# Masked causal state-space convolution and ternary-weight gated feed-forward with residual

A Trainium2 kernel in raw Bass, and a series of changes to it. Each change is traced through the code, then its result is given.

The kernel builds a convolution kernel per head, stores it in `k_back`, and reads it back as Toeplitz blocks in `toep`. Each of the T tiles of 128 rows is transposed, convolved into `conv_ps`, masked by length, quantised, multiplied by ternary gate and up weights, squared and gated into `inter`, requantised, and multiplied by `down_t` into `down_ps`, after which the residual is added. The sync, tensor, scalar and vector engines each run their own `body(m, j, p, k)`: passes 0 and 1 and those from `T - 2` on are unrolled with `k` set, and the rest run in a hardware loop with `k` as `None`. In pass `m` the gate and up products belong to tile `m`, the down product to tile `m - 1`, and the transpose and convolution to tile `m + 2`. Explicit semaphores order all reuse of the eight PSUM banks and of the SBUF buffers between different engines, and the down weights are transposed by `turn_down(g)` and copied out by `down_copy(g)` during passes 0 and 1.

## The inputs

The reference program's inputs, by name, type and shape:

~~~text
x: float32 [64, 32, 512]
itok_B_8_3872: int32 [64]
L0_cond_log_dt: float32 [32]
L0_cond_C: float32 [32, 64, 2]
L0_cond_log_A_real: float32 [32, 64]
L0_cond_A_imag: float32 [32, 64]
L0_cond_D: float32 [32]
L0_ffn_w_gate: float32 [1376, 512]
L0_ffn_w_up: float32 [1376, 512]
L0_ffn_w_down: float32 [512, 1376]
L0_ffn_s_gate: float32 [1]
L0_ffn_s_up: float32 [1]
L0_ffn_s_down: float32 [1]
~~~

## The kernel

This version passes the check below. Parts that the changes do not touch are left out, as marked.

~~~python
from contextlib import ExitStack
import concourse.bass as bass
from concourse import mybir
P = 128
ALU = mybir.AluOpType
ACT = mybir.ActivationFunctionType
AX = mybir.AxisListType
BF16 = mybir.dt.bfloat16
F32 = mybir.dt.float32
I32 = mybir.dt.int32
ROUND = 1.5 * 2.0 ** 23
EPS = 1e-5
SQRT7 = 7.0 ** 0.5
LOG2E = 1.4426950408889634
LN2_HI, LN2_LO = 0.693145751953125, 1.42860677e-06
TWO_PI = (6.28125, 0.0019352436065673828, 6.3618434e-08)
HALF_PI = 1.5707963267948966
def adaln_ffn(nc, x, length, log_dt, C, log_A_real, A_imag, Dskip,
              w_gate, w_up, w_down, s_gate, s_up, s_down, out):
    B, H, L = x.shape
    N = log_A_real.shape[1]
    I = w_gate.shape[0]
    assert B * 2 == P and L == 4 * P and N * 2 == P and w_gate.shape[1] == L
    T = B * H // P
    KB = L // P
    IB = -(-I // P)
    IR = I - (IB - 1) * P
    HG = H // 2
    JB = 32
    JA = L // JB
    CH = [(0, 464), (464, 464), (928, I - 928)]
    NC = len(CH)
    IG = -(-IB // 2)
    SPLIT = 6
    IT_SPLIT = 6
    k_back = nc.dram_tensor("k_back", [H, L + P], F32, kind="Internal")
    with ExitStack() as ctx:
        def sb(name, shape, dt=F32):
            return ctx.enter_context(nc.sbuf_tensor(name, shape, dt))
        def psum(name):
            return ctx.enter_context(nc.psum_tensor(name, [P, 512], F32))
        def sem(name):
            return ctx.enter_context(nc.semaphore(name))
        gate_ps = [psum("gate_ps0"), psum("gate_ps1")]
        up_ps = [psum("up_ps0"), psum("up_ps1")]
        tr_act_ps = psum("tr_act_ps")
        tr_dve_ps = psum("tr_dve_ps")
        conv_ps = psum("conv_ps")
        down_ps = psum("down_ps")
        wt_ps = [up_ps[0], up_ps[1], gate_ps[0], gate_ps[1]]
        down_bank = [down_ps, down_ps, conv_ps, down_ps, conv_ps, down_ps]
        ident = sb("ident", [P, P])
        ident_bf = sb("ident_bf", [P, P], BF16)
        averaging = sb("averaging", [P, P])
        zeros = sb("zeros", [HG, P])
        round_col = sb("round_col", [P, 1])
        unround_col = sb("unround_col", [P, 1])
# ... lines 58 to 154 left out
        w_rounded = sem("w_rounded")
        w_tern = [sem(f"w_tern{m}") for m in range(2)]
        w_turned = sem("w_turned")
        w_copied = sem("w_copied")
        down_tern = [sem(f"down_tern{i}") for i in range(2)]
        down_turned = sem("down_turned")
        down_copied = sem("down_copied")
        xt_turned = sem("xt_turned")
        xt_copied = sem("xt_copied")
        conv_done = sem("conv_done")
        y_masked = sem("y_masked")
        y_summed = sem("y_summed")
        yscale_ready = sem("yscale_ready")
        y_rounded = sem("y_rounded")
        y_quant = sem("y_quant")
        q_turned = sem("q_turned")
        q_copied = sem("q_copied")
        gu_done = sem("gu_done")
        relu_done = sem("relu_done")
        g2_ready = sem("g2_ready")
        inter_ready = sem("inter_ready")
        inter_quant = sem("inter_quant")
        it_turned = sem("it_turned")
        it_act_copied = sem("it_act_copied")
        it_dve_copied = sem("it_dve_copied")
        down_done = sem("down_done")
        out_ready = sem("out_ready")
        def wait(eng, s, v):
            if not isinstance(v, int) or v > 0:
                eng.wait_ge(s, v)
        def weight_part(m, i):
            first, n = (SPLIT * P, I) if m == 2 else (SPLIT, IB)
            cut = slice(0, first) if i == 0 else slice(first, n)
            return (slice(None), slice(None), cut) if m == 2 else (slice(None), cut, slice(None))
        def rows(t, tile, half):
            return t[:, bass.ds(2 * tile + half, 1), :].rearrange("b h s -> b (h s)")
        FIRST, LOOP0, LOOP1, LAST = -2, 2, T - 2, T
        def iterations(eng, body, last=LAST):
            for m in range(0, LOOP0):
                body(m, m // 2, m % 2, m)
            with eng.Fori(LOOP0 // 2, LOOP1 // 2) as i:
                for p in range(2):
                    body(2 * i + p, i, p, None)
            for m in range(LOOP1, last + 1):
                body(m, m // 2, m % 2, m)
        PAR_LOADS, REST_LOADS = 5, 7
        K_EARLY = 4
        K_PARTS = [(0, 0, K_EARLY), (0, K_EARLY, HG), (1, 0, HG)]
        block = ctx.enter_context(nc.Block())
        @block.sync
        def _(sp):
            for dst, src in (
                (par_in[:, 0], log_A_real.rearrange("(g h) n -> h g n", g=2)),
                (par_in[:, 1], A_imag.rearrange("(g h) n -> h g n", g=2)),
                (c_in[:].rearrange("h g n c -> h g (n c)"), C.rearrange("(g h) n c -> h g (n c)", g=2)),
            ):
                sp.dma_start(dst, src).then_inc(par_loaded, 16)
            def load_x(tile, j, p):
                for half in range(2):
                    sp.dma_start(x_in[p][half * B:(half + 1) * B, :], rows(x, tile, half)).then_inc(x_loaded[p], 16)
            def load_inner(m, w):
                full = w[0:(IB - 1) * P, :].rearrange("(c p) k -> p c k", p=P)
                sp.dma_start(raw[m][:, 0:SPLIT, :], full[:, 0:SPLIT, :]).then_inc(w_loaded[m][0], 16)
                sp.dma_start(raw[m][:, SPLIT:IB - 1, :], full[:, SPLIT:, :]).then_inc(w_loaded[m][1], 16)
                sp.dma_start(raw[m][0:IR, IB - 1, :], w[(IB - 1) * P:I, :]).then_inc(w_loaded[m][1], 16)
            load_inner(0, w_gate)
            load_inner(1, w_up)
# ... lines 222 to 224 left out
            for i in range(2):
                s = weight_part(2, i)
                sp.dma_start(raw[2][s], down_rows[s]).then_inc(w_loaded[2][i], 16)
            sp.wait_ge(zeros_ready, 1)
            for g in range(2):
                heads = k_back.ap()[g * HG:(g + 1) * HG]
                sp.dma_start(heads[:, L:L + P], zeros[:]).then_inc(k_zeroed, 16)
            def load_toep(tile, p):
                src = bass.AP(k_back, (2 * tile) * (L + P), [[1, P], [L + P, 2], [1, L]])
                sp.dma_start(toep[p][:], src).then_inc(toep_loaded[p], 16)
            def store_k(i):
                g, h0, h1 = K_PARTS[i]
                sp.wait_ge(k_ready, i + 1)
                dst = k_back.ap()[g * HG + h0:g * HG + h1, 0:L].rearrange("h (a b) -> a h b", b=JB)
                sp.dma_start(dst, k_sb[32 * i:32 * i + JA, h0:h1, :]).then_inc(k_stored[i], 16)
            store_k(0)
            sp.wait_ge(k_zeroed, 32)
# ... lines 242 to 248 left out
            def body(m, j, p, k):
                n = m + 2
                if k is None or k < T - 2:
                    sp.wait_ge(xt_turned, n - 1)
                    load_x(n, j + 1, p)
                    sp.wait_ge(conv_done, n - 1)
                    load_toep(n, p)
                if k is None or k >= 2:
                    sp.wait_ge(out_ready, m - 1)
                    for half in range(2):
                        sp.dma_start(rows(out, m - 2, half), o_sb[p][half * B:(half + 1) * B, :]).then_inc(stored[p], 16)
                if k is None or k < T:
                    for half in range(2):
                        sp.dma_start(x_res[p][half * B:(half + 1) * B, :], rows(x, m, half)).then_inc(res_loaded[p], 16)
# ... lines 263 to 266 left out
        def _(pool):
            nc.gpsimd.memset(ident[:], 0.0).then_inc(pool_consts, 1)
            nc.gpsimd.iota(steps_i, pattern=[[1, L]], base=0, channel_multiplier=0).then_inc(pool_consts, 1)
            pool.wait_ge(pool_consts, 1)
            nc.gpsimd.affine_select(out=ident[:], in_=ident[:], compare_op=ALU.not_equal, fill=1.0, base=0,
                                    pattern=[[-1, P]], channel_multiplier=1).then_inc(pool_consts, 1)
            for dst, src in (
                (d_in[0:1], Dskip[0:HG].rearrange("(a h) -> a h", a=1)),
                (d_in[N:N + 1], Dskip[HG:H].rearrange("(a h) -> a h", a=1)),
                (len_i[0:B], length.rearrange("(b a) -> b a", a=1)),
                (len_i[B:P], length.rearrange("(b a) -> b a", a=1)),
                (scl[:, 0:1], bass.AP(s_gate.tensor, 0, [[0, P], [1, 1]])),
                (scl[:, 1:2], bass.AP(s_up.tensor, 0, [[0, P], [1, 1]])),
                (scl[:, 2:3], bass.AP(s_down.tensor, 0, [[0, P], [1, 1]])),
            ):
                pool.dma_start(dst, src).then_inc(rest_loaded, 16)
            def weight_round(m, i):
                pool.wait_ge(winv_ready, m + 1)
                s = weight_part(m, i)
                nc.gpsimd.tensor_scalar(raw[m][s], raw[m][s], winv[:, m:m + 1], ROUND,
                                        ALU.mult, ALU.add).then_inc(w_rounded, 1)
            def weight_unround(m, i):
                pool.wait_ge(w_rounded, 5)
                s = weight_part(m, i)
                nc.gpsimd.tensor_scalar(tern[m][s], raw[m][s], 1.0, -ROUND,
                                        ALU.mult, ALU.add).then_inc(down_tern[i], 1)
            weight_round(0, 0)
            steps_done = [0]
            def step(ins):
                ins.then_inc(pool_step, 1)
                steps_done[0] += 1
                pool.wait_ge(pool_step, steps_done[0])
            def both(a):
                return a.broadcast_to([P, 2, HG])
            tt = nc.gpsimd.tensor_tensor
            pool.wait_ge(cs_inputs, 1)
            w = f[:, :, 0:HG, 1]
            tt(c1[:], w, both(par[:, 2:3]), ALU.mult)
            step(tt(c2[:], w, both(par[:, 3:4]), ALU.mult))
            tt(cs[:, 0], c1[:, 0], c2[:, 1], ALU.subtract)
            step(tt(cs[:, 1], c1[:, 1], c2[:, 0], ALU.add))
            tt(c1[:], cs[:], both(avec[:, 0:1]), ALU.mult)
            step(tt(c2[:], cs[:], both(avec[:, 1:2]), ALU.mult))
            tt(cs[:, 0], c1[:, 0], c2[:, 1], ALU.add)
            step(tt(cs[:, 1], c1[:, 1], c2[:, 0], ALU.subtract))
            tt(cs[:], cs[:], both(inv_a2[:, 2:3]), ALU.mult).then_inc(cs_ready, 1)
            weight_round(0, 1)
            for i in range(2):
                weight_round(1, i)
            weight_round(2, 1)
            weight_unround(2, 1)
        @block.tensor
        def _(pe):
# ... lines 320 to 325 left out
            def mean(m):
                pe.wait_ge(w_summed, 2 * (m + 1))
                wait(pe, winv_ready, m)
                for i in range(2):
                    mm = pe.matmul(down_ps[:, m:m + 1], averaging[:], wsum[:, m, i:i + 1],
                                   start=(i == 0), stop=(i == 1))
                mm.then_inc(w_mean_ps, 1)
            def xt(n, j, p):
                pe.wait_ge(x_loaded[p], 32 * (j + 1))
                wait(pe, xt_copied, n)
                wait(pe, it_act_copied, n - 2)
                for i in range(KB):
                    mm = pe.transpose(tr_act_ps[:, i * P:(i + 1) * P], x_in[p][:, i * P:(i + 1) * P], ident[:])
                mm.then_inc(xt_turned, 1)
            def conv(n, j, p):
                pe.wait_ge(xt_copied, n + 1)
                pe.wait_ge(toep_loaded[p], 16 * (j + 1))
                wait(pe, y_masked, n)
                for i in range(KB):
                    for half in range(2):
                        mm = pe.matmul(conv_ps[half * B:(half + 1) * B, 0:L - i * P],
                                       x_t[:, i, half * B:(half + 1) * B], toep[p][:, half, i * P:L],
                                       start=(i == 0), stop=(i == KB - 1))
                mm.then_inc(conv_done, 1)
            def qt(n):
                pe.wait_ge(y_quant, n + 1)
                wait(pe, q_copied, n)
                wait(pe, it_dve_copied, n - 1)
                for i in range(KB):
                    mm = pe.transpose(tr_dve_ps[:, i * P // 2:(i + 1) * P // 2].bitcast(BF16),
                                      y_q[:, i * P:(i + 1) * P], ident_bf[:])
                mm.then_inc(q_turned, 1)
            def turn_inner(m, g0, groups):
                for g in groups:
                    k = g0 + g
                    pe.wait_ge(w_tern[m], 1 if 2 * g + 2 <= SPLIT else 2)
                    wait(pe, w_copied, k - 3)
                    bank = wt_ps[k % 4][:].bitcast(BF16).rearrange("p (k c) -> p k c", k=KB)
                    for c in range(2 * g, min(2 * g + 2, IB)):
                        r = P if c < IB - 1 else IR
                        o = (c - 2 * g) * P
                        for i in range(KB):
                            mm = pe.transpose(bank[:, i, o:o + r], tern[m][0:r, c, i * P:(i + 1) * P],
                                              ident_bf[0:r, 0:r])
                    mm.then_inc(w_turned, 1)
            def turn_down(g):
                pe.wait_ge(down_tern[0 if 2 * g + 2 <= SPLIT else 1], 1)
                earlier = [h for h in range(g) if down_bank[h] is down_bank[g]]
                if earlier:
                    pe.wait_ge(down_copied, earlier[-1] + 1)
                if down_bank[g] is conv_ps:
                    pe.wait_ge(y_masked, 3)
                bank = down_bank[g][:].bitcast(BF16).rearrange("p (c o) -> p c o", c=2)
                for c in range(2 * g, min(2 * g + 2, IB)):
                    r = P if c < IB - 1 else IR
                    for i in range(KB):
                        mm = pe.transpose(bank[0:r, c - 2 * g, i * P:(i + 1) * P],
                                          tern[2][:, i, c * P:c * P + r], ident_bf[:])
                mm.then_inc(down_turned, 1)
            def keep_clock(n):
                for _ in range(n):
                    pe.matmul(conv_ps[:], ident_bf[:], steps[:, 0:L // 2].bitcast(BF16), start=True, stop=True)
            mean(0)
            pe.wait_ge(ident_ready, 1)
# ... lines 390 to 395 left out
            def k_head(i, h):
                g = K_PARTS[i][0]
                one, rows_g = slice(g * N, g * N + 1), slice(g * N, (g + 1) * N)
                dst = tr_dve_ps[32 * i:32 * i + JA, h * JB:(h + 1) * JB]
                pe.matmul(dst, d_sel[one, :], d_row[one, h], start=True, stop=False)
                pe.matmul(dst, ka[rows_g, 0, h], kb1[rows_g, h], start=False, stop=False)
                return pe.matmul(dst, ka[rows_g, 1, h], f[rows_g, 1, h, 0:JB], start=False, stop=True)
            for h in range(K_EARLY):
                mm = k_head(0, h)
# ... lines 405 to 418 left out
            qt(0)
            pe.wait_ge(w_copied, 2 * IG)
            def products(m, p, c):
                c0, cn = CH[c]
                bank = (NC * p + c) % 2
                pe.wait_ge(q_copied, m + 1)
                wait(pe, relu_done, NC * m + c - 1)
                wait(pe, inter_ready, NC * m + c - 1)
                for i in range(KB):
                    pe.matmul(gate_ps[bank][:, 0:cn], q_t[p][:, i, :], gate_t[:, i, c0:c0 + cn],
                              start=(i == 0), stop=(i == KB - 1))
                    mm = pe.matmul(up_ps[bank][:, 0:cn], q_t[p][:, i, :], up_t[:, i, c0:c0 + cn],
                                   start=(i == 0), stop=(i == KB - 1))
                mm.then_inc(gu_done, 1)
            def turn_inter(m, k):
                pe.wait_ge(inter_quant, m)
                pe.wait_ge(xt_copied, m + 2 if k is None else min(k + 2, T))
                for c in range(IT_SPLIT):
                    mm = pe.transpose(tr_act_ps[:, c * P // 2:(c + 1) * P // 2].bitcast(BF16),
                                      inter_q[:, c * P:(c + 1) * P], ident_bf[:])
                mm.then_inc(it_turned, 1)
                pe.wait_ge(q_copied, m + 1 if k is None else min(k + 1, T))
                for c in range(IT_SPLIT, IB):
                    r = P if c < IB - 1 else IR
                    o = (c - IT_SPLIT) * P // 2
                    mm = pe.transpose(tr_dve_ps[0:r, o:o + P // 2].bitcast(BF16),
                                      inter_q[:, c * P:c * P + r], ident_bf[:])
                mm.then_inc(it_turned, 1)
            def down(m, k):
                pe.wait_ge(it_act_copied, m)
                if k == 1:
                    pe.wait_ge(down_copied, IG)
                wait(pe, out_ready, m - 1)
                for c in range(IB):
                    if c == IT_SPLIT:
                        pe.wait_ge(it_dve_copied, m)
                    r = P if c < IB - 1 else IR
                    mm = pe.matmul(down_ps[:], i_t[0:r, c, :], down_t[0:r, c, :],
                                   start=(c == 0), stop=(c == IB - 1))
                mm.then_inc(down_done, 1)
            def body(m, j, p, k):
                if k is None or k < T:
                    products(m, p, 0)
                if k == 0:
                    mean(2)
                if k == 1:
                    turn_down(1)
                if k is None or k >= 1:
                    turn_inter(m, k)
                if k is None or k < T:
                    products(m, p, 1)
                    if k == 1:
                        turn_down(2)
                        turn_down(3)
                    products(m, p, 2)
                    if k == 1:
                        turn_down(4)
                        turn_down(5)
                if k is None or k < T - 2:
                    xt(m + 2, j + 1, p)
                if k is None or k >= 1:
                    down(m, k)
                if k is None or k < T - 1:
                    qt(m + 1)
                if k is None or k < T - 2:
                    conv(m + 2, j + 1, p)
                if k == 0:
                    turn_down(0)
            iterations(pe, body)
        @block.scalar
        def _(act):
            def part(tensors, m, i):
                return tensors[m][weight_part(m, i)]
            def weight_sum(m, i):
                act.wait_ge(w_loaded[m][i], 16 if m == 2 or i == 0 else 32)
                nc.scalar.activation(part(tern, m, i), part(raw, m, i), ACT.Abs,
                                     accum_out=wsum[:, m, i:i + 1]).then_inc(w_summed, 1)
            def weight_tern(m, i):
                act.wait_ge(w_rounded, 2 * m + i + 1)
                nc.scalar.activation(part(tern, m, i), part(raw, m, i), ACT.Sign,
                                     bias=unround_col[:]).then_inc(w_tern[m], 1)
            def down_copy(g):
                act.wait_ge(down_turned, g + 1)
                c = 2 * g
                bank = down_bank[g][:].bitcast(BF16)
                if c < IB - 1:
                    dst, src = down_t[:, c:c + 2, :], bank.rearrange("p (c o) -> p c o", c=2)
                else:
                    dst, src = down_t[0:IR, c, :], bank[0:IR, 0:L]
                nc.scalar.activation(dst, src, ACT.Sign).then_inc(down_copied, 1)
            def xt_copy(n):
                act.wait_ge(xt_turned, n + 1)
                nc.scalar.copy(x_t[:].rearrange("p k t -> p (k t)"), tr_act_ps[:]).then_inc(xt_copied, 1)
            def y_sum(n, p):
                act.wait_ge(y_masked, n + 1)
                nc.scalar.activation(y_r[:], y[:], ACT.Abs, accum_out=ysum[p][:]).then_inc(y_summed, 1)
            def y_round(n):
                act.wait_ge(yscale_ready, n + 1)
                nc.scalar.activation(y_r[:], y[:], ACT.Identity, bias=round_col[:],
                                     scale=yscale[:]).then_inc(y_rounded, 1)
            for g in range(2):
                act.dma_start(ldt_in[:, g:g + 1],
                              log_dt[g * HG:(g + 1) * HG].rearrange("(h a) -> h a", a=1)).then_inc(par_loaded, 16)
            act.wait_ge(dve_consts, 1)
            weight_sum(0, 0)
            weight_sum(0, 1)
# ... lines 525 to 536 left out
            def body(m, j, p, k):
                def relu_square(c):
                    cn = CH[c][1]
                    bank = (NC * p + c) % 2
                    act.wait_ge(gu_done, NC * m + c + 1)
                    wait(act, inter_ready, NC * m + c - 1)
                    nc.scalar.activation(g2[bank][:, 0:cn], gate_ps[bank][:, 0:cn], ACT.Relu,
                                         scale=gu_scale[p][:, 0:1]).then_inc(relu_done, 1)
                    act.wait_ge(relu_done, NC * m + c + 1)
                    nc.scalar.activation(g2[bank][:, 0:cn], g2[bank][:, 0:cn],
                                         ACT.Square).then_inc(g2_ready, 1)
                if k is None or k < T:
                    act.wait_ge(yscale_ready, m + 1)
                    relu_square(0)
                if k == 1:
                    down_copy(1)
                if k is None or k < T - 1:
                    y_sum(m + 1, 1 - p)
                if k is None or k >= 1:
                    act.wait_ge(it_turned, 2 * m - 1)
                    nc.scalar.copy(i_t[:, 0:IT_SPLIT, :].rearrange("p c t -> p (c t)"),
                                   tr_act_ps[:, 0:IT_SPLIT * P // 2].bitcast(BF16)).then_inc(it_act_copied, 1)
                if k is None or k < T:
                    relu_square(1)
                if k == 1:
                    down_copy(2)
                if k is None or k < T - 1:
                    y_round(m + 1)
                if k == 1:
                    down_copy(3)
                if k is None or k < T:
                    relu_square(2)
                if k == 1:
                    down_copy(4)
                    down_copy(5)
                if k is None or k < T - 2:
                    xt_copy(m + 2)
                if k == 0:
                    down_copy(0)
            iterations(act, body)
        @block.vector
        def _(dve):
            v = nc.vector
            count = [0]
            def mark(ins):
                ins.then_inc(dve_step, 1)
                count[0] += 1
                return count[0]
            def after(n):
                dve.wait_ge(dve_step, n)
            def step(ins):
                after(mark(ins))
            v.memset(f[:, :, :, 0], 0.0)
            v.memset(round_col[:], ROUND)
            v.memset(unround_col[:], -ROUND)
            for m in range(2):
                v.memset(raw[m][IR:P, IB - 1, :], 0.0)
            v.memset(averaging[:], 1.0 / (I * L)).then_inc(dve_consts, 1)
            v.memset(zeros[:], 0.0).then_inc(zeros_ready, 1)
            v.memset(d_sel[:, 0:JA - 1], 0.0)
            v.memset(d_sel[:, JA - 1:JA], 1.0)
            v.memset(d_row[:], 0.0)
            dve.wait_ge(pool_consts, 3)
            v.tensor_copy(steps[:], steps_i)
            v.tensor_copy(ident_bf[:], ident[:]).then_inc(ident_ready, 1)
            dve.wait_ge(par_loaded, 16 * PAR_LOADS)
            v.tensor_copy(par_in[:, 2], c_in[:, :, :, 0])
            v.tensor_copy(par_in[:, 3], c_in[:, :, :, 1])
            v.tensor_copy(par_in[:, 4], ldt_in[:].rearrange("h (g a) -> h g a", a=1).broadcast_to([HG, 2, N])
                          ).then_inc(par_packed, 1)
            dve.wait_ge(par_turned, 1)
            v.tensor_copy(par[:].rearrange("p i h -> p (i h)"), tr_act_ps[:, 0:5 * HG]).then_inc(par_copied, 1)
            dve.wait_ge(par_copied, 1)
            FACT = [1.0]
            for d in range(1, 8):
# ... lines 612 to 716 left out
            v.scalar_tensor_tensor(out=f[:, 1, :, 1], in0=em[:], scalar=1.0, in1=tz[:, 1],
                                   op0=ALU.add, op1=ALU.mult).then_inc(cs_inputs, 1)
            dve.wait_ge(cs_inputs, 1)
            def double(k, n, heads):
                fr, fi = f[:, 0, 0:heads, 1:n + 1], f[:, 1, 0:heads, 1:n + 1]
# ... lines 722 to 732 left out
            def weight_mean(m, step=step):
                dve.wait_ge(w_mean_ps, m + 1)
                v.tensor_copy(wscale[:, m:m + 1], down_ps[:, m:m + 1])
                step(v.tensor_scalar(weps[:, m:m + 1], down_ps[:, m:m + 1], EPS, None, ALU.add))
                v.reciprocal(winv[:, m:m + 1], weps[:, m:m + 1]).then_inc(winv_ready, 1)
            k = 1
            while k < JB:
# ... lines 740 to 743 left out
                if k == JB:
                    weight_mean(1)
            dve.wait_ge(cs_ready, 1)
            csr, csi = (cs[:, c].rearrange("p (h a) -> p h a", a=1).broadcast_to([P, HG, JA]) for c in range(2))
            ar, ai = f[:, 0, HG:2 * HG, 0:JA], f[:, 1, HG:2 * HG, 0:JA]
# ... lines 749 to 752 left out
            v.tensor_tensor(ts[3], ai, csr, ALU.mult)
            dve.wait_ge(rest_loaded, 16 * REST_LOADS)
            for g in range(2):
                v.tensor_copy(d_row[g * N:g * N + 1, :, 0], d_in[g * N:g * N + 1, :])
            step(v.tensor_scalar(kb1[:], f[:, 0, 0:HG, 0:JB], 1.0, None, ALU.add))
            v.tensor_tensor(ka[:, 0, :, ::-1], ts[0], ts[1], ALU.subtract)
            v.scalar_tensor_tensor(out=ka[:, 1, :, ::-1], in0=ts[2], scalar=-1.0, in1=ts[3],
                                   op0=ALU.mult, op1=ALU.subtract).then_inc(tables_ready, 1)
            def weight_copy(m, g):
                k = m * IG + g
                dve.wait_ge(w_turned, k + 1)
                c0, c1 = 2 * g * P, min((2 * g + 2) * P, I)
                bank = wt_ps[k % 4][:].bitcast(BF16).rearrange("p (k c) -> p k c", k=KB)
                v.tensor_copy((gate_t, up_t)[m][:, :, c0:c1], bank[:, :, 0:c1 - c0]).then_inc(w_copied, 1)
            def y_mask(n):
                dve.wait_ge(conv_done, n + 1)
                v.scalar_tensor_tensor(out=y[:], in0=steps[:], scalar=lens[:], in1=conv_ps[:, ::-1],
                                       op0=ALU.is_lt, op1=ALU.mult).then_inc(y_masked, 1)
            def y_scale(n, p, step):
                dve.wait_ge(y_summed, n + 1)
                v.tensor_scalar(beta[p][:], ysum[p][:], 1.0 / L, None, ALU.mult)
                step(v.tensor_scalar(ybe[:], ysum[p][:], 1.0 / L, EPS, ALU.mult, ALU.add))
                step(v.reciprocal(yinv[:], ybe[:]))
                v.tensor_scalar(gu_scale[p][:], wscale[:, 0:2], beta[p][:], None, ALU.mult)
                v.tensor_scalar(yscale[:], yinv[:], SQRT7, None, ALU.mult).then_inc(yscale_ready, 1)
            def y_quantise(n):
                dve.wait_ge(y_rounded, n + 1)
                v.tensor_scalar(y_q[:], y_r[:], ROUND, -8.0, ALU.subtract, ALU.max).then_inc(y_quant, 1)
            def q_copy(n, p):
                dve.wait_ge(q_turned, n + 1)
                v.tensor_scalar(q_t[p][:].rearrange("p k t -> p (k t)"), tr_dve_ps[:, 0:L // 2].bitcast(BF16),
                                7.0, None, ALU.min).then_inc(q_copied, 1)
            def k_copy(i):
                g, h0, h1 = K_PARTS[i]
                dve.wait_ge(k_summed, min(i, 1) + 1)
                rows_i = slice(32 * i, 32 * i + JA)
                bank = tr_dve_ps[rows_i, :].rearrange("a (h b) -> a h b", b=JB)
                v.tensor_copy(k_sb[rows_i, h0:h1, :], bank[:, h0:h1, ::-1]).then_inc(k_ready, 1)
            weight_copy(0, 0)
            weight_copy(0, 1)
            k_copy(0)
            weight_copy(0, 2)
            v.tensor_copy(lens[:], len_i[:])
            step(v.tensor_tensor(wscale[:, 0:2], wscale[:, 0:2], scl[:, 0:2], ALU.mult))
            k_copy(1)
            k_copy(2)
            for g in range(3, IG):
                weight_copy(0, g)
            for g in range(2):
                weight_copy(1, g)
            y_mask(0)
            weight_copy(1, 2)
            y_scale(0, 0, step)
            weight_copy(1, 3)
            weight_copy(1, 4)
            y_quantise(0)
            weight_copy(1, 5)
            q_copy(0, 0)
            y_mask(1)
            STEPS = 7
            BEFORE = [count[0]]
            def body(m, j, p, k):
                done = [0]
                def step(ins):
                    ins.then_inc(dve_step, 1)
                    done[0] += 1
                    dve.wait_ge(dve_step, BEFORE[0] + done[0] if k is not None
                                else BEFORE[0] + STEPS * (m - LOOP0) + done[0])
                def gated(c):
                    c0, cn = CH[c]
                    bank = (NC * p + c) % 2
                    dve.wait_ge(g2_ready, NC * m + c + 1)
                    v.scalar_tensor_tensor(out=inter[:, c0:c0 + cn], in0=up_ps[bank][:, 0:cn],
                                           scalar=gu_scale[p][:, 1:2], in1=g2[bank][:, 0:cn],
                                           op0=ALU.mult, op1=ALU.mult).then_inc(inter_ready, 1)
                    dve.wait_ge(inter_ready, NC * m + c + 1)
                    return v.tensor_reduce(imax[:, c:c + 1], inter[:, c0:c0 + cn], AX.X, ALU.max,
                                           apply_absolute_value=True)
                if k == 0:
                    weight_mean(2, step)
                    dve.wait_ge(winv_ready, 3)
                    v.scalar_tensor_tensor(out=wscale_dn[:], in0=wscale[:, 2:3], scalar=1.0 / 127.0,
                                           in1=scl[:, 2:3], op0=ALU.mult, op1=ALU.mult)
                    s = weight_part(2, 0)
                    step(v.tensor_scalar(raw[2][s], raw[2][s], winv[:, 2:3], ROUND, ALU.mult, ALU.add))
                if k is None or 1 <= k < T:
                    dve.wait_ge(inter_quant, m)
                if k is None or k < T:
                    gated(0)
                if k is None or k < T - 1:
                    y_scale(m + 1, 1 - p, step)
                if k is None or k >= 1:
                    dve.wait_ge(it_turned, 2 * m)
                    nb = IB - 1 - IT_SPLIT
                    v.tensor_copy(i_t[:, IT_SPLIT:IB - 1, :].rearrange("p c t -> p (c t)"),
                                  tr_dve_ps[:, 0:nb * P // 2].bitcast(BF16))
                    v.tensor_copy(i_t[0:IR, IB - 1, :], tr_dve_ps[0:IR, nb * P // 2:(nb + 1) * P // 2].bitcast(BF16)
                                  ).then_inc(it_dve_copied, 1)
                if k is None or k < T:
                    gated(1)
                if k is None or k < T - 1:
                    y_quantise(m + 1)
                if k == 0:
                    v.tensor_scalar(tern[2][s], raw[2][s], ROUND, None, ALU.subtract).then_inc(down_tern[0], 1)
                if k is None or k < T:
                    step(gated(2))
                if k is None or k < T - 1:
                    q_copy(m + 1, 1 - p)
                if k is None or k < T:
                    step(v.tensor_reduce(gamma[:], imax[:], AX.X, ALU.max))
                    v.tensor_scalar(oscale[p][:], gamma[:], wscale_dn[:], None, ALU.mult)
                    step(v.tensor_scalar(gam127[:], gamma[:], EPS, 1.0 / 127.0, ALU.add, ALU.mult))
                    step(v.reciprocal(iscale[:], gam127[:]))
                    step(v.tensor_scalar(inter[:], inter[:], iscale[:], ROUND, ALU.mult, ALU.add))
                    v.tensor_scalar(inter_q[:], inter[:], ROUND, None, ALU.subtract).then_inc(inter_quant, 1)
                if k is None or k >= 1:
                    dve.wait_ge(down_done, m)
                    half = (m - 1) // 2 if k is not None else (j - 1 + p)
                    dve.wait_ge(res_loaded[1 - p], 32 * (half + 1))
                    if k is None or half > 0:
                        dve.wait_ge(stored[1 - p], 32 * half)
                    v.scalar_tensor_tensor(out=o_sb[1 - p][:], in0=down_ps[:], scalar=oscale[1 - p][:],
                                           in1=x_res[1 - p][:], op0=ALU.mult, op1=ALU.add).then_inc(out_ready, 1)
                if k is None or k < T - 2:
                    y_mask(m + 2)
                if k is not None:
                    BEFORE[0] += done[0]
                else:
                    assert done[0] == STEPS, done
                    if p == 1:
                        BEFORE[0] += STEPS * (LOOP1 - LOOP0)
            iterations(dve, body)
_INS = ['x', 'itok_B_8_3872', 'L0_cond_log_dt', 'L0_cond_C', 'L0_cond_log_A_real', 'L0_cond_A_imag', 'L0_cond_D',
        'L0_ffn_w_gate', 'L0_ffn_w_up', 'L0_ffn_w_down', 'L0_ffn_s_gate', 'L0_ffn_s_up', 'L0_ffn_s_down']
_OUTS = [((64, 32, 512), 'float32')]
def kernel(**inputs):
# ... lines 889 to 894 left out
    for name in _INS:
        a = _np.ascontiguousarray(inputs[name])
        arrays[f"in_{name}_dram"] = a
        args.append(nc.dram_tensor(f"in_{name}_dram", a.shape, _mybir.dt.from_np(a.dtype), kind="ExternalInput").ap())
    for i, (shape, dtype) in enumerate(_OUTS):
        dt = _mybir.dt.from_np(_np.dtype(dtype))
        args.append(nc.dram_tensor(f"out_{i}_dram", shape, dt, kind="ExternalOutput").ap())
# ... lines 902 to 905 left out
~~~

## The check

Each version is built for the chip and then run in the instruction-level simulator with its race detector on. The run must end, and the outputs must be finite and agree with the reference within bounds. A version can fail by a data race (a PSUM bank conflict among them), a semaphore race, a deadlock, NaN or inf, wrong values, a read of memory that it has not written, or a refusal by the build. The simulator fills memory that was never written with NaN and refuses most reads of bytes that still belong to an earlier tile.

## Change 1, to the kernel above

~~~diff
--- before.py
+++ after.py
@@ -468,14 +468,17 @@
                 if k is None or k < T:
                     products(m, p, 1)
                     if k == 1:
-                        turn_down(2)
                         turn_down(3)
                     products(m, p, 2)
                     if k == 1:
                         turn_down(4)
-                        turn_down(5)
                 if k is None or k < T - 2:
                     xt(m + 2, j + 1, p)
+                if k == 0:
+                    turn_down(0)
+                    conv(2, 1, 0)
+                if k == 1:
+                    turn_down(5)
                 if k is None or k >= 1:
                     down(m, k)
                 if k is None or k < T - 1:
~~~

The tensor engine's first two passes are reordered: `turn_down(0)` and `conv(2, 1, 0)` are added after `xt` at `k == 0`, `turn_down(2)` is dropped, and `turn_down(5)` moves after `xt`. Two things are to be checked: whether each group is turned once, in the order `down_copy(g)` expects from `down_turned`, and whether `conv_done` rises once per tile, so that `y_mask` reads a finished `conv_ps`.

At `k == 0` PE now issues `xt`, `turn_down(0)`, `conv(2, 1, 0)`, `qt(1)`, then the body's own `conv(m + 2, j + 1, p)` and its own `turn_down(0)`. For `g == 0` the list `earlier` is empty, so each call waits only for `down_tern[0]` at 1. The first call raises `down_turned` to 1 and releases `down_copy(0)`, a scalar-engine read of `down_ps`. PE's waits in between reach no further along the scalar engine than `xt_copied` 3, the copy in front of `down_copy(0)`; `qt(1)` waits on the vector engine. The second `turn_down(0)` therefore writes `down_ps` with nothing placing it after that read. The Trainium skill's page "PSUM — Partial Sum Buffer" calls this a bank collision that the hardware does not arbitrate.

`conv_done` rises twice for tile 2. `y_mask(2)` waits for 3, which the first `conv` supplies, so the second is unordered against it on `conv_ps`. That read stands behind `q_copy(1, 1)` and two passes over `inter`, while PE needs eight matmuls after `qt(1)`, so the `down_ps` fault is met first.

Verdict: it fails with a data race.

Result: the version failed with a data race.

~~~text
PsumBankConflict: PSUM bank conflict (core 0): PE WRITE(down_ps) and the earlier Activation READ(down_ps) both use PSUM bank 7, partitions 0-31, and nothing orders them: the earlier instruction is Activation instruction #26 and engine PE is only synchronized with Activation instructions through #25. Two engines may not access one 2048-byte PSUM bank within the same 32-partition quadrant at the same time, reads included and whether or not their bytes overlap (here partitions 0-127 on Activation and 0-127 on PE): the bank is one single-ported RAM per partition and the hardware does not arbitrate. On trn2 the NEFF runs to completion and NRT reports TRAINIUM_NC_ERROR_TYPE_PSUM_COLLISION (NRT_EXEC_COMPLETED_WITH_ERR, code 1004), a colliding read can return corrupted data and a colliding Activation or DVE write is mostly dropped; measured for every pairing of a PE write, an Activation read or write and a DVE read or write in one block, clean across quadrants and across banks. Order the two with a semaphore wait, or put them on different banks. (neuron-cc's scheduler fences such pairs, in a pass concourse does not run; Tile serializes the accesses to each PSUM bank.)
[cut]
~~~

## Change 2, to the kernel above

~~~diff
--- before.py
+++ after.py
@@ -48,7 +48,6 @@
         conv_ps = psum("conv_ps")
         down_ps = psum("down_ps")
         wt_ps = [up_ps[0], up_ps[1], gate_ps[0], gate_ps[1]]
-        down_bank = [down_ps, down_ps, conv_ps, down_ps, conv_ps, down_ps]
         ident = sb("ident", [P, P])
         ident_bf = sb("ident_bf", [P, P], BF16)
         averaging = sb("averaging", [P, P])
@@ -169,6 +168,7 @@
         y_quant = sem("y_quant")
         q_turned = sem("q_turned")
         q_copied = sem("q_copied")
+        gu_scale_ready = sem("gu_scale_ready")
         gu_done = sem("gu_done")
         relu_done = sem("relu_done")
         g2_ready = sem("g2_ready")
@@ -370,12 +370,8 @@
                     mm.then_inc(w_turned, 1)
             def turn_down(g):
                 pe.wait_ge(down_tern[0 if 2 * g + 2 <= SPLIT else 1], 1)
-                earlier = [h for h in range(g) if down_bank[h] is down_bank[g]]
-                if earlier:
-                    pe.wait_ge(down_copied, earlier[-1] + 1)
-                if down_bank[g] is conv_ps:
-                    pe.wait_ge(y_masked, 3)
-                bank = down_bank[g][:].bitcast(BF16).rearrange("p (c o) -> p c o", c=2)
+                wait(pe, down_copied, g)
+                bank = down_ps[:].bitcast(BF16).rearrange("p (c o) -> p c o", c=2)
                 for c in range(2 * g, min(2 * g + 2, IB)):
                     r = P if c < IB - 1 else IR
                     for i in range(KB):
@@ -462,28 +458,31 @@
                 if k == 0:
                     mean(2)
                 if k == 1:
-                    turn_down(1)
+                    turn_down(2)
                 if k is None or k >= 1:
                     turn_inter(m, k)
                 if k is None or k < T:
                     products(m, p, 1)
                     if k == 1:
-                        turn_down(2)
                         turn_down(3)
                     products(m, p, 2)
                     if k == 1:
                         turn_down(4)
-                        turn_down(5)
                 if k is None or k < T - 2:
                     xt(m + 2, j + 1, p)
+                if k == 0:
+                    turn_down(0)
+                    conv(2, 1, 0)
+                if k == 1:
+                    turn_down(5)
                 if k is None or k >= 1:
                     down(m, k)
                 if k is None or k < T - 1:
                     qt(m + 1)
-                if k is None or k < T - 2:
+                if k == 0:
+                    turn_down(1)
+                elif k is None or k < T - 2:
                     conv(m + 2, j + 1, p)
-                if k == 0:
-                    turn_down(0)
             iterations(pe, body)
         @block.scalar
         def _(act):
@@ -500,7 +499,7 @@
             def down_copy(g):
                 act.wait_ge(down_turned, g + 1)
                 c = 2 * g
-                bank = down_bank[g][:].bitcast(BF16)
+                bank = down_ps[:].bitcast(BF16)
                 if c < IB - 1:
                     dst, src = down_t[:, c:c + 2, :], bank.rearrange("p (c o) -> p c o", c=2)
                 else:
@@ -568,11 +567,12 @@
                     relu_square(2)
                 if k == 1:
                     down_copy(4)
-                    down_copy(5)
                 if k is None or k < T - 2:
                     xt_copy(m + 2)
                 if k == 0:
                     down_copy(0)
+                if k == 1:
+                    down_copy(5)
             iterations(act, body)
         @block.vector
         def _(dve):
@@ -773,7 +773,6 @@
                 v.tensor_scalar(beta[p][:], ysum[p][:], 1.0 / L, None, ALU.mult)
                 step(v.tensor_scalar(ybe[:], ysum[p][:], 1.0 / L, EPS, ALU.mult, ALU.add))
                 step(v.reciprocal(yinv[:], ybe[:]))
-                v.tensor_scalar(gu_scale[p][:], wscale[:, 0:2], beta[p][:], None, ALU.mult)
                 v.tensor_scalar(yscale[:], yinv[:], SQRT7, None, ALU.mult).then_inc(yscale_ready, 1)
             def y_quantise(n):
                 dve.wait_ge(y_rounded, n + 1)
@@ -788,6 +787,9 @@
                 rows_i = slice(32 * i, 32 * i + JA)
                 bank = tr_dve_ps[rows_i, :].rearrange("a (h b) -> a h b", b=JB)
                 v.tensor_copy(k_sb[rows_i, h0:h1, :], bank[:, h0:h1, ::-1]).then_inc(k_ready, 1)
+            def gu_scales(n, p):
+                v.tensor_scalar(gu_scale[p][:], wscale[:, 0:2], beta[p][:], None,
+                                ALU.mult).then_inc(gu_scale_ready, 1)
             weight_copy(0, 0)
             weight_copy(0, 1)
             k_copy(0)
@@ -806,6 +808,7 @@
             weight_copy(1, 3)
             weight_copy(1, 4)
             y_quantise(0)
+            gu_scales(0, 0)
             weight_copy(1, 5)
             q_copy(0, 0)
             y_mask(1)
@@ -835,12 +838,12 @@
                                            in1=scl[:, 2:3], op0=ALU.mult, op1=ALU.mult)
                     s = weight_part(2, 0)
                     step(v.tensor_scalar(raw[2][s], raw[2][s], winv[:, 2:3], ROUND, ALU.mult, ALU.add))
-                if k is None or 1 <= k < T:
-                    dve.wait_ge(inter_quant, m)
                 if k is None or k < T:
                     gated(0)
                 if k is None or k < T - 1:
                     y_scale(m + 1, 1 - p, step)
+                if k == 0:
+                    v.tensor_scalar(tern[2][s], raw[2][s], ROUND, None, ALU.subtract).then_inc(down_tern[0], 1)
                 if k is None or k >= 1:
                     dve.wait_ge(it_turned, 2 * m)
                     nb = IB - 1 - IT_SPLIT
@@ -852,8 +855,6 @@
                     gated(1)
                 if k is None or k < T - 1:
                     y_quantise(m + 1)
-                if k == 0:
-                    v.tensor_scalar(tern[2][s], raw[2][s], ROUND, None, ALU.subtract).then_inc(down_tern[0], 1)
                 if k is None or k < T:
                     step(gated(2))
                 if k is None or k < T - 1:
@@ -865,6 +866,8 @@
                     step(v.reciprocal(iscale[:], gam127[:]))
                     step(v.tensor_scalar(inter[:], inter[:], iscale[:], ROUND, ALU.mult, ALU.add))
                     v.tensor_scalar(inter_q[:], inter[:], ROUND, None, ALU.subtract).then_inc(inter_quant, 1)
+                if k is None or k < T - 1:
+                    gu_scales(m + 1, 1 - p)
                 if k is None or k >= 1:
                     dve.wait_ge(down_done, m)
                     half = (m - 1) // 2 if k is not None else (j - 1 + p)
~~~

All down-weight transposes now go through `down_ps`, some of them at other points of passes 0 and 1, and `gu_scale` is computed later, in `gu_scales`, while the vector engine's `inter_quant` wait is removed. Two things are to be checked: whether `relu_square` reads `gu_scale[p]` only after `gu_scales` has written it for that tile, and whether `gated(0)` overwrites `inter` only after `inter_q` has been computed from it.

`gu_scale[1]` gets its first write from `gu_scales(1, 1)`, late in the vector engine's `k == 0` body. Its first reader is the Relu of `relu_square(0)` at `m == 1`. That pass still opens with `act.wait_ge(yscale_ready, m + 1)`, and `yscale_ready` reaches 2 in `y_scale(1, 1)`, which no longer writes `gu_scale`. The Relu also waits for `inter_ready` 2 and `gu_done` 4. The latter follows `products(1, 1, 0)`, which needs `q_copied` 2, and six vector instructions, two over all of `inter`, stand between `q_copy(1, 1)` and `gu_scales(1, 1)`. No engine waits on `gu_scale_ready`. After `q_copy(1, 1)` PE needs eight matmuls of 464 columns, then the Relu reads a tile that nothing has filled.

`inter_q` at `m == 0` reads `inter`, and `gated(0)` at `m == 1` overwrites columns 0 to 463. Its remaining wait, `g2_ready` 4, also reaches back only to `q_copy(1, 1)`, so no semaphore orders this pair of vector instructions. `g2_ready` 4 is raised after that Relu, so the unfilled read is met first.

Verdict: it reads memory that it has not written, or goes out of bounds.

Result: the version read memory that it had not written, or went out of bounds.

~~~text
RuntimeError: Attempt to read data for sbuf tensor gu_scale1 (id: 78) accessed memory that's uninitialized
~~~

## Change 3, to the kernel above

~~~diff
--- before.py
+++ after.py
@@ -48,7 +48,6 @@
         conv_ps = psum("conv_ps")
         down_ps = psum("down_ps")
         wt_ps = [up_ps[0], up_ps[1], gate_ps[0], gate_ps[1]]
-        down_bank = [down_ps, down_ps, conv_ps, down_ps, conv_ps, down_ps]
         ident = sb("ident", [P, P])
         ident_bf = sb("ident_bf", [P, P], BF16)
         averaging = sb("averaging", [P, P])
@@ -169,6 +168,7 @@
         y_quant = sem("y_quant")
         q_turned = sem("q_turned")
         q_copied = sem("q_copied")
+        gu_scale_ready = sem("gu_scale_ready")
         gu_done = sem("gu_done")
         relu_done = sem("relu_done")
         g2_ready = sem("g2_ready")
@@ -370,12 +370,8 @@
                     mm.then_inc(w_turned, 1)
             def turn_down(g):
                 pe.wait_ge(down_tern[0 if 2 * g + 2 <= SPLIT else 1], 1)
-                earlier = [h for h in range(g) if down_bank[h] is down_bank[g]]
-                if earlier:
-                    pe.wait_ge(down_copied, earlier[-1] + 1)
-                if down_bank[g] is conv_ps:
-                    pe.wait_ge(y_masked, 3)
-                bank = down_bank[g][:].bitcast(BF16).rearrange("p (c o) -> p c o", c=2)
+                wait(pe, down_copied, g)
+                bank = down_ps[:].bitcast(BF16).rearrange("p (c o) -> p c o", c=2)
                 for c in range(2 * g, min(2 * g + 2, IB)):
                     r = P if c < IB - 1 else IR
                     for i in range(KB):
@@ -462,28 +458,31 @@
                 if k == 0:
                     mean(2)
                 if k == 1:
-                    turn_down(1)
+                    turn_down(2)
                 if k is None or k >= 1:
                     turn_inter(m, k)
                 if k is None or k < T:
                     products(m, p, 1)
                     if k == 1:
-                        turn_down(2)
                         turn_down(3)
                     products(m, p, 2)
                     if k == 1:
                         turn_down(4)
-                        turn_down(5)
                 if k is None or k < T - 2:
                     xt(m + 2, j + 1, p)
+                if k == 0:
+                    turn_down(0)
+                    conv(2, 1, 0)
+                if k == 1:
+                    turn_down(5)
                 if k is None or k >= 1:
                     down(m, k)
                 if k is None or k < T - 1:
                     qt(m + 1)
-                if k is None or k < T - 2:
+                if k == 0:
+                    turn_down(1)
+                elif k is None or k < T - 2:
                     conv(m + 2, j + 1, p)
-                if k == 0:
-                    turn_down(0)
             iterations(pe, body)
         @block.scalar
         def _(act):
@@ -500,7 +499,7 @@
             def down_copy(g):
                 act.wait_ge(down_turned, g + 1)
                 c = 2 * g
-                bank = down_bank[g][:].bitcast(BF16)
+                bank = down_ps[:].bitcast(BF16)
                 if c < IB - 1:
                     dst, src = down_t[:, c:c + 2, :], bank.rearrange("p (c o) -> p c o", c=2)
                 else:
@@ -545,21 +544,21 @@
                     act.wait_ge(relu_done, NC * m + c + 1)
                     nc.scalar.activation(g2[bank][:, 0:cn], g2[bank][:, 0:cn],
                                          ACT.Square).then_inc(g2_ready, 1)
-                if k is None or k < T:
-                    act.wait_ge(yscale_ready, m + 1)
-                    relu_square(0)
                 if k == 1:
                     down_copy(1)
+                if k is None or k < T:
+                    act.wait_ge(gu_scale_ready, m + 1)
+                    relu_square(0)
                 if k is None or k < T - 1:
                     y_sum(m + 1, 1 - p)
+                if k == 1:
+                    down_copy(2)
                 if k is None or k >= 1:
                     act.wait_ge(it_turned, 2 * m - 1)
                     nc.scalar.copy(i_t[:, 0:IT_SPLIT, :].rearrange("p c t -> p (c t)"),
                                    tr_act_ps[:, 0:IT_SPLIT * P // 2].bitcast(BF16)).then_inc(it_act_copied, 1)
                 if k is None or k < T:
                     relu_square(1)
-                if k == 1:
-                    down_copy(2)
                 if k is None or k < T - 1:
                     y_round(m + 1)
                 if k == 1:
@@ -568,11 +567,12 @@
                     relu_square(2)
                 if k == 1:
                     down_copy(4)
-                    down_copy(5)
                 if k is None or k < T - 2:
                     xt_copy(m + 2)
                 if k == 0:
                     down_copy(0)
+                if k == 1:
+                    down_copy(5)
             iterations(act, body)
         @block.vector
         def _(dve):
@@ -773,7 +773,6 @@
                 v.tensor_scalar(beta[p][:], ysum[p][:], 1.0 / L, None, ALU.mult)
                 step(v.tensor_scalar(ybe[:], ysum[p][:], 1.0 / L, EPS, ALU.mult, ALU.add))
                 step(v.reciprocal(yinv[:], ybe[:]))
-                v.tensor_scalar(gu_scale[p][:], wscale[:, 0:2], beta[p][:], None, ALU.mult)
                 v.tensor_scalar(yscale[:], yinv[:], SQRT7, None, ALU.mult).then_inc(yscale_ready, 1)
             def y_quantise(n):
                 dve.wait_ge(y_rounded, n + 1)
@@ -788,6 +787,9 @@
                 rows_i = slice(32 * i, 32 * i + JA)
                 bank = tr_dve_ps[rows_i, :].rearrange("a (h b) -> a h b", b=JB)
                 v.tensor_copy(k_sb[rows_i, h0:h1, :], bank[:, h0:h1, ::-1]).then_inc(k_ready, 1)
+            def gu_scales(n, p):
+                v.tensor_scalar(gu_scale[p][:], wscale[:, 0:2], beta[p][:], None,
+                                ALU.mult).then_inc(gu_scale_ready, 1)
             weight_copy(0, 0)
             weight_copy(0, 1)
             k_copy(0)
@@ -806,6 +808,7 @@
             weight_copy(1, 3)
             weight_copy(1, 4)
             y_quantise(0)
+            gu_scales(0, 0)
             weight_copy(1, 5)
             q_copy(0, 0)
             y_mask(1)
@@ -835,8 +838,6 @@
                                            in1=scl[:, 2:3], op0=ALU.mult, op1=ALU.mult)
                     s = weight_part(2, 0)
                     step(v.tensor_scalar(raw[2][s], raw[2][s], winv[:, 2:3], ROUND, ALU.mult, ALU.add))
-                if k is None or 1 <= k < T:
-                    dve.wait_ge(inter_quant, m)
                 if k is None or k < T:
                     gated(0)
                 if k is None or k < T - 1:
~~~

All down-weight transposes now go through `down_ps`, the scalar engine's copies are reordered, and `relu_square(0)` now waits on `gu_scale_ready`, which `gu_scales` raises. Two things are to be checked: whether `turn_down` and `down_copy` alternate on `down_ps` without either engine waiting in a cycle, and whether `gu_scales` runs for every tile, so that `gu_scale_ready` reaches `m + 1`.

`turn_down(g)` waits for `down_copied` at `g`, and `down_copy(g)` for `down_turned` at `g + 1`. In pass 0 `turn_down(0)` needs no copy, and `turn_down(1)` needs `down_copy(0)`, which follows `xt_copy(2)`; `xt(2)` is already issued by then. In pass 1 `turn_down(2)` needs `down_copy(1)`, the first scalar work of that pass. This exchange contains no cycle of its own.

`gu_scale_ready` is raised only inside `gu_scales`, and its only call is `gu_scales(0, 0)` before the loop; no `body` calls it. The count stays at 1. At `m == 0` the scalar engine needs 1 and passes. At `m == 1` it finishes `down_copy(1)` and stops at `act.wait_ge(gu_scale_ready, m + 1)`, which needs 2.

`g2_ready` then stays at 3, and the vector engine's `gated(0)` waits for 4. `down_copy(2)` stands behind the stopped wait, so `down_copied` stays at 2, and PE stops in `turn_down(3)`, which needs 3. `out_ready` stays at 0, and the sync engine's store at `m == 2` needs 1. The removed `inter_quant` wait leaves no semaphore between `inter_q` and `gated(0)`, both on the vector engine, but that write is never reached.

Verdict: it deadlocks.

Result: the version deadlocked.

~~~text
DeadlockException: Deadlock detected!
simulate(): machine quiescent with 33 timeline(s) still parked — deadlock:
  core 0 I-1165: parked on SemWait { wait: SyncWait { sync_type: semaphore, id: 156, ant_name: Some("gu_scale_ready"), wait_mode: sem_ge_imm, wait_value: Some(2), wait_reg: None }, receive_overhead_ns: 4 }
  core 0 I-1628: parked on SemWait { wait: SyncWait { sync_type: semaphore, id: 159, ant_name: Some("g2_ready"), wait_mode: sem_ge_imm, wait_value: Some(4), wait_reg: None }, receive_overhead_ns: 7 }
  core 0 I-1630: parked on DeviceAcquire { device: Engine { engine: DVE, component: WAIT_STAGE }, role: OTHER, parts: DeviceParts { mask: 65535, mode: 0 } }
  core 0 I-1632: parked on DeviceAcquire { device: Engine { engine: DVE, component: WAIT_STAGE }, role: OTHER, parts: DeviceParts { mask: 65535, mode: 0 } }
[cut]
~~~

## Change 4, to the kernel above

~~~diff
--- before.py
+++ after.py
@@ -568,11 +568,12 @@
                     relu_square(2)
                 if k == 1:
                     down_copy(4)
-                    down_copy(5)
                 if k is None or k < T - 2:
                     xt_copy(m + 2)
                 if k == 0:
                     down_copy(0)
+                if k == 1:
+                    down_copy(5)
             iterations(act, body)
         @block.vector
         def _(dve):
~~~

At `k == 1` the scalar engine now issues `down_copy(5)` after `xt_copy(m + 2)` instead of before it. Two things are to be checked: whether the tensor engine can reach and finish `xt(3)` without `down_copy(5)` having run, so that `xt_turned` arrives, and whether `down(1)` starts writing `down_ps` and reading `down_t` only after `down_copy(5)` has finished.

On PE, `products(1, 1, 2)` is followed by `turn_down(4)`, `turn_down(5)`, `xt(3, 1, 1)` and `down(1, 1)`. `turn_down(4)` has `earlier` equal to [2] and waits for `down_copied` 3 and `y_masked` 3; `turn_down(5)` has [0, 1, 3] and waits for 4. Copies 0 to 3 supply those counts, all ahead of `relu_square(2)` on the scalar queue. `xt(3, 1, 1)` waits for `x_loaded[1]` at 64, whose load needs `xt_turned` 2, for `xt_copied` 3 from pass 0, and for `it_act_copied` 1, raised before `relu_square(1)`. None of these needs `down_copy(5)`. `xt_turned` reaches 4, `xt_copy(3)` runs, and `down_copy(5)` finds `down_turned` at 6.

`down(1, 1)` contains `pe.wait_ge(down_copied, IG)`, six for the six groups. The scalar engine still issues copies 0 to 5 in order, and each increment is attached to the copying instruction, so the sixth arrives when `down_copy(5)` completes. The first matmul of `down`, which writes `down_ps` and reads `down_t`, stands after that wait. `xt(3, 1, 1)` precedes the wait on PE, so no circle closes.

Verdict: it passes the check.

Result: the version passed the check.
